# A change to a kernel

A Trainium2 kernel in Tile for eight cores. Each change is traced through the code before it is run; then its result is given, and at the end why.

## The inputs

From the reference program:

~~~python
kernel_name = 'mk_rec_standalone_d1_rec_r8_756f7b'
_drawn_inputs = setup_float32
def setup_float32(seed: int=0):
    np.random.seed(seed)
    _w = jnp.asarray
    def _rec_inputs():
        import jax
        import jax.numpy as jnp
        _rk = jax.random.key(0)
        r_x = -7.10856e-05 + 0.999911 * jax.random.normal(jax.random.fold_in(_rk, 1), (512, 512, 64), jnp.float32)
        return r_x
    r_x = _rec_inputs()
    def _L0_rec_setup():
        import jax, jax.numpy as jnp
        import numpy as np
        B, DIM, C = (256, 512, 64)
        INTER = DIM // 4
        EPS = 1e-05
        key = jax.random.key(0)
        ks = jax.random.split(key, 14)
        def n(k, shape, scale=0.05):
            return jax.random.normal(k, shape, dtype=jnp.float32) * scale
        return {'x': jax.random.normal(ks[0], (B, DIM, C), dtype=jnp.float32), 'W1': n(ks[1], (C, INTER, DIM)), 'b1': n(ks[2], (C, INTER)), 'g1': 1.0 + n(ks[3], (C, INTER)), 'be1': n(ks[4], (C, INTER)), 'm1': n(ks[5], (C, INTER)), 'v1': jax.random.uniform(ks[6], (C, INTER), dtype=jnp.float32, minval=0.5, maxval=1.5), 'W2': n(ks[7], (C, DIM, INTER)), 'b2': n(ks[8], (C, DIM)), 'g2': 1.0 + n(ks[9], (C, DIM)), 'be2': n(ks[10], (C, DIM)), 'm2': n(ks[11], (C, DIM)), 'v2': jax.random.uniform(ks[12], (C, DIM), dtype=jnp.float32, minval=0.5, maxval=1.5)}
    _L0_rec_all = _L0_rec_setup()
    _L0_rec_in = {k: v for k, v in _L0_rec_all.items() if k in ('W1', 'b1', 'g1', 'be1', 'm1', 'v1', 'W2', 'b2', 'g2', 'be2', 'm2', 'v2')}
    del _L0_rec_all
    return {'r_x': r_x, 'L0_rec_W1': _L0_rec_in['W1'], 'L0_rec_b1': _L0_rec_in['b1'], 'L0_rec_g1': _L0_rec_in['g1'], 'L0_rec_be1': _L0_rec_in['be1'], 'L0_rec_m1': _L0_rec_in['m1'], 'L0_rec_v1': _L0_rec_in['v1'], 'L0_rec_W2': _L0_rec_in['W2'], 'L0_rec_b2': _L0_rec_in['b2'], 'L0_rec_g2': _L0_rec_in['g2'], 'L0_rec_be2': _L0_rec_in['be2'], 'L0_rec_m2': _L0_rec_in['m2'], 'L0_rec_v2': _L0_rec_in['v2']}
def setup_float32(seed=0):
    import zlib
    import numpy as np
    out = dict(_drawn_inputs(seed))
    spreads = {}
    factors = {'L0_rec_b1': 5.659,
     'L0_rec_g1': 4.965,
     'L0_rec_be1': 5.899,
     'L0_rec_m1': 5.697,
     'L0_rec_g2': 200.0,
     'L0_rec_be2': 24.268,
     'L0_rec_v2': 21.836}
    for name, (base, spread) in spreads.items():
        noise = np.random.default_rng([zlib.crc32(name.encode()), seed]).standard_normal(out[name].shape)
        drawn = base * np.exp(spread * noise) if base else spread * noise
        out[name] = jnp.asarray(drawn.astype(out[name].dtype))
    for name, factor in factors.items():
        out[name] = (out[name] * factor).astype(out[name].dtype)
    return out
def setup_inputs():
    return {k: jnp.asarray(v).astype(jnp.bfloat16) for k, v in setup_float32(0).items()}
~~~

## The kernel

This version passes the check below.

~~~python
from contextlib import ExitStack
from concourse import bass, mybir
from concourse.kernels.custom_comms.operand import get_peer_info
from concourse.libnrt import ArmIdentity
from concourse.masks import make_identity
BF = mybir.dt.bfloat16
F32 = mybir.dt.float32
ACT = mybir.ActivationFunctionType
ALU = mybir.AluOpType
EPS = 1e-5
AXES = ("core_a", "core_b", "hbm")
def input_shard_spec():
    spec = {"r_x": (None, None, AXES)}
    for n in ("W1", "W2"):
        spec["L0_rec_" + n] = (AXES, None, None)
    for n in ("b1", "g1", "be1", "m1", "v1", "b2", "g2", "be2", "m2", "v2"):
        spec["L0_rec_" + n] = (AXES, None)
    return spec
def kernel(tc, ins, outs):
    nc = tc.nc
    pid = nc.partition_id()
    x = ins["r_x"]
    p = {k[len("L0_rec_"):]: v for k, v in ins.items() if k != "r_x"}
    out = outs[0]
    NC = 8
    NJ = 4
    NQ = 4
    NSLOT = 3
    by_logical = {}
    for k in range(128):
        a = ArmIdentity(k, n=128)
        by_logical[a.logical] = a
    with ExitStack() as es:
        const = es.enter_context(tc.tile_pool(name="const", bufs=1))
        raw = es.enter_context(tc.tile_pool(name="raw", bufs=5))
        work = es.enter_context(tc.tile_pool(name="work", bufs=2))
        ypool = es.enter_context(tc.tile_pool(name="ypool", bufs=3))
        opool = es.enter_context(tc.tile_pool(name="opool", bufs=4))
        tp = es.enter_context(tc.psum_pool(name="tp", bufs=3))
        hp = es.enter_context(tc.psum_pool(name="hp", bufs=2))
        yp = es.enter_context(tc.psum_pool(name="yp", bufs=3))
        recv = [const.tile([128, 7, 128, 8], BF, name=f"recv{s}") for s in range(NSLOT)]
        W1n = raw.tile([128, NC, 512], BF, name="W1n", tag="raw")
        W2n = raw.tile([128, NQ, NC, 128], BF, name="W2n", tag="raw")
        xn = []
        w1v = p["W1"][:, :, :].rearrange("c i d -> i c d")
        nc.sync.dma_start(out=W1n[:, 0:4, :], in_=w1v[:, 0:4, :])
        nc.sync.dma_start(out=W1n[:, 4:8, :], in_=w1v[:, 4:8, :])
        x0 = raw.tile([128, 512, NC], BF, name="x0", tag="raw")
        nc.scalar.dma_start(out=x0[:, 0:256, :], in_=x[0:128, 0:256, :])
        nc.scalar.dma_start(out=x0[:, 256:512, :], in_=x[0:128, 256:512, :])
        prm = const.tile([40, 5, 128], BF, name="prm")
        order = ("v", "g", "b", "m", "be")
        for n, nm in enumerate(order):
            nc.gpsimd.dma_start(
                out=prm[0:32, n, :], in_=p[nm + "2"][:, :].flatten().rearrange("(r e) -> r e", e=128)
            )
            nc.scalar.dma_start(out=prm[32:40, n, :], in_=p[nm + "1"][:, :])
        w2v = p["W2"][:, :, :].rearrange("c (q d) i -> d q c i", d=128)
        for q in range(NQ):
            nc.sync.dma_start(out=W2n[:, q, :, :], in_=w2v[:, q, :, :])
        xn.append(x0)
        for j in range(1, NJ):
            xj = raw.tile([128, 512, NC], BF, name=f"x{j}", tag="raw")
            nc.sync.dma_start(out=xj[:], in_=x[j * 128:(j + 1) * 128, :, :])
            xn.append(xj)
        ident = const.tile([128, 128], BF, name="ident")
        make_identity(nc, ident[:])
        identf = const.tile([128, 128], F32, name="identf")
        nc.vector.tensor_copy(identf[:], ident[:])
        ones = const.tile([2, 128], BF, name="ones")
        nc.vector.memset(ones[:], 1.0)
        st = const.tile([40, 2, 128], F32, name="st")
        tmp = const.tile([40, 128], F32, name="tmpf")
        epsc = const.tile([40, 1], F32, name="epsc")
        nc.vector.memset(epsc[:], EPS)
        nc.scalar.activation(tmp[:], prm[:, 0, :], ACT.Sqrt, bias=epsc[:])
        rs = const.tile([40, 128], F32, name="rs")
        nc.vector.reciprocal(rs[:], tmp[:])
        nc.vector.tensor_tensor(st[:, 0, :], rs[:], prm[:, 1, :], op=ALU.mult)
        nc.vector.tensor_tensor(tmp[:], prm[:, 2, :], prm[:, 3, :], op=ALU.subtract)
        nc.vector.tensor_tensor(tmp[:], tmp[:], st[:, 0, :], op=ALU.mult)
        nc.vector.tensor_tensor(st[:, 1, :], tmp[:], prm[:, 4, :], op=ALU.add)
        hilo = const.tile([32, 2, 128], BF, name="hilo")
        nc.vector.tensor_copy(hilo[:, 0, :], st[0:32, 1, :])
        nc.vector.tensor_tensor(hilo[:, 1, :], st[0:32, 1, :], hilo[:, 0, :], op=ALU.subtract)
        t2 = const.tile([2, NC, 512], BF, name="t2")
        for n in range(2):
            nc.scalar.dma_start(
                out=t2[n:n + 1, :, :].rearrange("o c (q d) -> o (c q) d", d=128), in_=hilo[:, n, :]
            )
        pst = hp.tile([128, 2, 40], F32, name="pst", tag="h")
        for n in range(2):
            nc.tensor.transpose(pst[:, n, :], st[:, n, :], identf[0:40, 0:40])
        stT = const.tile([128, 2, 40], F32, name="stT")
        nc.vector.tensor_copy(stT[:], pst[:])
        W1T = const.tile([128, NC, 4, 128], BF, name="W1T")
        W2T = const.tile([128, NQ, NC, 128], BF, name="W2T")
        W2s = const.tile([128, NQ, NC, 128], BF, name="W2s")
        def w1_pair(c0):
            t = tp.tile([128, 2, 4, 128], BF, name="w1t", tag="tp")
            for c in range(2):
                for k in range(4):
                    nc.tensor.transpose(t[:, c, k, :], W1n[:, c0 + c, k * 128:(k + 1) * 128], ident[:])
            nc.vector.tensor_copy(W1T[:, c0:c0 + 2, :, :], t[:])
        def w2_block(q):
            for c in range(NC):
                s = stT[:, 0, c * 4 + q:c * 4 + q + 1]
                if q == 0:
                    nc.vector.tensor_scalar_mul(W2s[:, q, c, :], W2n[:, q, c, :], s)
                else:
                    nc.scalar.activation(W2s[:, q, c, :], W2n[:, q, c, :], ACT.Copy, scale=s)
            t = tp.tile([128, NC, 128], BF, name="w2t", tag="tp")
            for c in range(NC):
                nc.tensor.transpose(t[:, c, :], W2s[:, q, c, :], ident[:])
            nc.vector.tensor_copy(W2T[:, q, :, :], t[:])
        def x_pair(j, xT, c0):
            t = tp.tile([128, 2, 4, 128], BF, name="xt", tag="tp")
            for c in range(2):
                for k in range(4):
                    nc.tensor.transpose(t[:, c, k, :], xn[j][:, k * 128:(k + 1) * 128, c0 + c], ident[:])
            nc.vector.tensor_copy(xT[:, c0:c0 + 2, :, :], t[:])
        def hidden(xT, hT, c0):
            ph = hp.tile([128, 4, 128], F32, name="ph", tag="h")
            for c in range(4):
                for k in range(4):
                    nc.tensor.matmul(
                        ph[:, c, :], W1T[:, c0 + c, k, :], xT[:, c0 + c, k, :], start=(k == 0), stop=(k == 3)
                    )
            for c in range(4):
                cc = 32 + c0 + c
                nc.scalar.activation(
                    hT[:, c0 + c, :], ph[:, c, :], ACT.Relu,
                    bias=stT[:, 1, cc:cc + 1], scale=stT[:, 0, cc:cc + 1],
                )
        def second(hT, y, q):
            for c0 in (0, 4):
                py = yp.tile([128, 4, 128], F32, name="py", tag="y")
                nc.tensor.matmul(
                    py[:], ones[:], t2[:, c0:c0 + 4, q * 128:(q + 1) * 128], start=True, stop=False
                )
                for c in range(4):
                    nc.tensor.matmul(
                        py[:, c, :], hT[:, c0 + c, :], W2T[:, q, c0 + c, :], start=False, stop=(c == 3)
                    )
                nc.scalar.activation(
                    y[:, q, :, c0:c0 + 4].rearrange("p d c -> p c d"), py[:], ACT.Sigmoid
                )
        ys = {}
        def compute(j):
            xT = work.tile([128, NC, 4, 128], BF, name="xT", tag="xT")
            hT = work.tile([128, NC, 128], BF, name="hT", tag="hT")
            y = ypool.tile([128, NQ, 128, NC], BF, name="y", tag="y")
            ys[j] = y
            for c0 in (0, 4):
                for cc in (c0, c0 + 2):
                    if j == 0:
                        w1_pair(cc)
                    x_pair(j, xT, cc)
                hidden(xT, hT, c0)
            for q in range(NQ):
                if j == 0:
                    w2_block(q)
                second(hT, y, q)
        cc = es.enter_context(
            tc.collective(
                replica_groups=[list(range(8))], shared_outs=[r[:] for r in recv], sems=16 + NSLOT
            )
        )
        got, credits = cc.sems[:16], cc.sems[16:]
        def exchange(k):
            j, q = divmod(k, NQ)
            s = k % NSLOT
            credit = credits[s]
            for arm in tc.SwitchCoreId([mybir.EngineType.Pool], n=128):
                rank = arm.logical % 8
                base = arm.logical - rank
                if rank == 0:
                    if k == 0:
                        cc.wait_entry_barrier(synchronizes=[recv[0][:]])
                    if k >= NSLOT:
                        for r in range(1, 8):
                            to = by_logical[base + r].pa
                            info = get_peer_info(arm.pa, to)
                            cc.remote_sem_update(
                                credit, pid=to.pnc, routing_id=to.rid,
                                dma_engine_mask=info.peer_dma_mask & -info.peer_dma_mask,
                                release=[recv[s][:]],
                            )
                    cc.wait_inc(got[k], inc_total(arm, base), acquire=[recv[s][:]])
                else:
                    if k >= NSLOT:
                        cc.wait_inc(credit, 1, acquire=[recv[s][:]], block_collective=True)
                    to = by_logical[base].pa
                    info = get_peer_info(arm.pa, to)
                    cc.remote_dma(
                        recv[s][:, rank - 1, :, :].rearrange("p d c -> p (d c)"),
                        ys[j][:, q, :, :].rearrange("p d c -> p (d c)"),
                        remote_sem=got[k], pid=to.pnc, routing_id=to.rid,
                        dma_engine_mask=info.peer_dma_mask,
                    )
        def inc_total(arm, base):
            return sum(
                get_peer_info(by_logical[base + r].pa, arm.pa).peer_dma_mask.bit_count() for r in range(1, 8)
            )
        def assemble(k):
            j, q = divmod(k, NQ)
            s = k % NSLOT
            with tc.If(pid == 0):
                for half in range(2):
                    d = slice(half * 64, half * 64 + 64)
                    o = opool.tile([128, 64, 64], BF, name="o", tag="o")
                    nc.vector.tensor_copy(o[:, :, 0:8], ys[j][:, q, d, :])
                    nc.vector.tensor_copy(
                        o[:, :, 8:64].rearrange("p d (r c) -> p r d c", c=8), recv[s][:, :, d, :]
                    )
                    d0 = q * 128 + half * 64
                    nc.sync.dma_start(out=out[j * 128:(j + 1) * 128, d0:d0 + 64, :], in_=o[:])
        compute(0)
        compute(1)
        for k in range(16):
            exchange(k)
            assemble(k)
            if k == 3:
                compute(2)
            if k == 7:
                compute(3)
~~~

## The check

Each version is built for the chip and then run in the instruction-level simulator with its race detector on. The run must end, and the outputs must be finite and agree with the reference within bounds. A version can fail by a data race, a semaphore race, a deadlock, NaN or inf, wrong values, a read of memory that it has not written, or a refusal by the build. The simulator fills memory that was never written with NaN and refuses most reads of bytes that still belong to an earlier tile. Tile gives a tile its slot at its first write; tiles of one tag take their slots in the order in which the code first writes them, while other ready work may be reordered; a deadlock over slots is found when the kernel is built.

## Change 1, to the kernel above

~~~diff
--- before.py
+++ after.py
@@ -18,116 +18,120 @@
     return spec
 def kernel(tc, ins, outs):
     nc = tc.nc
-    pid = nc.partition_id()
+    ET = mybir.EngineType
+    pid = nc.partition_id(engines=[ET.SP, ET.DVE])
     x = ins["r_x"]
     p = {k[len("L0_rec_"):]: v for k, v in ins.items() if k != "r_x"}
     out = outs[0]
     NC = 8
     NJ = 4
     NQ = 4
-    NSLOT = 3
-    by_logical = {}
-    for k in range(128):
-        a = ArmIdentity(k, n=128)
-        by_logical[a.logical] = a
+    NSLOT = 5
+    NCH = NJ * NQ
+    arms = [ArmIdentity(k, n=128) for k in range(128)]
+    by_logical = {a.logical: a for a in arms}
+    def credit_table():
+        rows = []
+        for a in arms:
+            row, used = [], 0
+            if a.logical % 8 == 0:
+                for r in (4, 5, 6, 7, 1, 2, 3):
+                    to = by_logical[a.logical + r]
+                    free = get_peer_info(a.pa, to.pa).peer_dma_mask & ~used
+                    bit = free & -free
+                    used |= bit
+                    row.append((int(to), bit.bit_length() - 1))
+            rows.append(tuple(row))
+        return tuple(rows)
+    table = credit_table()
     with ExitStack() as es:
         const = es.enter_context(tc.tile_pool(name="const", bufs=1))
-        raw = es.enter_context(tc.tile_pool(name="raw", bufs=5))
+        raw = es.enter_context(tc.tile_pool(name="raw", bufs=4))
         work = es.enter_context(tc.tile_pool(name="work", bufs=2))
-        ypool = es.enter_context(tc.tile_pool(name="ypool", bufs=3))
-        opool = es.enter_context(tc.tile_pool(name="opool", bufs=4))
+        ypool = es.enter_context(tc.tile_pool(name="ypool", bufs=5))
+        opool = es.enter_context(tc.tile_pool(name="opool", bufs=3))
         tp = es.enter_context(tc.psum_pool(name="tp", bufs=3))
         hp = es.enter_context(tc.psum_pool(name="hp", bufs=2))
         yp = es.enter_context(tc.psum_pool(name="yp", bufs=3))
         recv = [const.tile([128, 7, 128, 8], BF, name=f"recv{s}") for s in range(NSLOT)]
         W1n = raw.tile([128, NC, 512], BF, name="W1n", tag="raw")
+        xn = [raw.tile([128, 512, NC], BF, name="x0", tag="raw")]
         W2n = raw.tile([128, NQ, NC, 128], BF, name="W2n", tag="raw")
-        xn = []
-        w1v = p["W1"][:, :, :].rearrange("c i d -> i c d")
-        nc.sync.dma_start(out=W1n[:, 0:4, :], in_=w1v[:, 0:4, :])
-        nc.sync.dma_start(out=W1n[:, 4:8, :], in_=w1v[:, 4:8, :])
-        x0 = raw.tile([128, 512, NC], BF, name="x0", tag="raw")
-        nc.scalar.dma_start(out=x0[:, 0:256, :], in_=x[0:128, 0:256, :])
-        nc.scalar.dma_start(out=x0[:, 256:512, :], in_=x[0:128, 256:512, :])
         prm = const.tile([40, 5, 128], BF, name="prm")
-        order = ("v", "g", "b", "m", "be")
-        for n, nm in enumerate(order):
-            nc.gpsimd.dma_start(
-                out=prm[0:32, n, :], in_=p[nm + "2"][:, :].flatten().rearrange("(r e) -> r e", e=128)
-            )
-            nc.scalar.dma_start(out=prm[32:40, n, :], in_=p[nm + "1"][:, :])
-        w2v = p["W2"][:, :, :].rearrange("c (q d) i -> d q c i", d=128)
-        for q in range(NQ):
-            nc.sync.dma_start(out=W2n[:, q, :, :], in_=w2v[:, q, :, :])
-        xn.append(x0)
-        for j in range(1, NJ):
-            xj = raw.tile([128, 512, NC], BF, name=f"x{j}", tag="raw")
-            nc.sync.dma_start(out=xj[:], in_=x[j * 128:(j + 1) * 128, :, :])
-            xn.append(xj)
         ident = const.tile([128, 128], BF, name="ident")
         make_identity(nc, ident[:])
+        w1v = p["W1"][:, :, :].rearrange("c i d -> i c d")
+        w2v = p["W2"][:, :, :].rearrange("c (q d) i -> d q c i", d=128)
+        def load_w1(c0):
+            nc.sync.dma_start(out=W1n[:, c0:c0 + 2, :], in_=w1v[:, c0:c0 + 2, :])
+        def load_w2(q):
+            nc.sync.dma_start(out=W2n[:, q, :, :], in_=w2v[:, q, :, :])
+        with tc.manual_schedule(engines={ET.SP, ET.Activation}):
+            for n, nm in enumerate(("v", "g", "b", "m", "be")):
+                nc.scalar.dma_start(out=prm[32:40, n, :], in_=p[nm + "1"][:, :])
+                nc.gpsimd.dma_start(
+                    out=prm[0:32, n, :], in_=p[nm + "2"][:, :].flatten().rearrange("(r e) -> r e", e=128)
+                )
+            nc.sync.dma_start(out=xn[0][:, 0:256, :], in_=x[0:128, 0:256, :])
+            nc.sync.dma_start(out=xn[0][:, 256:512, :], in_=x[0:128, 256:512, :])
+            load_w1(0)
+            load_w1(2)
+            load_w2(0)
+            load_w1(4)
+            load_w1(6)
+            for q in range(1, NQ):
+                load_w2(q)
         identf = const.tile([128, 128], F32, name="identf")
-        nc.vector.tensor_copy(identf[:], ident[:])
-        ones = const.tile([2, 128], BF, name="ones")
-        nc.vector.memset(ones[:], 1.0)
+        sel = const.tile([32, NQ, 128], BF, name="sel")
+        mask = const.tile([32, NC], BF, name="mask")
+        selc = const.tile([32, NQ], BF, name="selc")
+        epsc = const.tile([40, 1], F32, name="epsc")
         st = const.tile([40, 2, 128], F32, name="st")
+        sq = const.tile([40, 128], F32, name="sq")
         tmp = const.tile([40, 128], F32, name="tmpf")
-        epsc = const.tile([40, 1], F32, name="epsc")
-        nc.vector.memset(epsc[:], EPS)
-        nc.scalar.activation(tmp[:], prm[:, 0, :], ACT.Sqrt, bias=epsc[:])
         rs = const.tile([40, 128], F32, name="rs")
-        nc.vector.reciprocal(rs[:], tmp[:])
-        nc.vector.tensor_tensor(st[:, 0, :], rs[:], prm[:, 1, :], op=ALU.mult)
-        nc.vector.tensor_tensor(tmp[:], prm[:, 2, :], prm[:, 3, :], op=ALU.subtract)
-        nc.vector.tensor_tensor(tmp[:], tmp[:], st[:, 0, :], op=ALU.mult)
-        nc.vector.tensor_tensor(st[:, 1, :], tmp[:], prm[:, 4, :], op=ALU.add)
         hilo = const.tile([32, 2, 128], BF, name="hilo")
-        nc.vector.tensor_copy(hilo[:, 0, :], st[0:32, 1, :])
-        nc.vector.tensor_tensor(hilo[:, 1, :], st[0:32, 1, :], hilo[:, 0, :], op=ALU.subtract)
-        t2 = const.tile([2, NC, 512], BF, name="t2")
-        for n in range(2):
-            nc.scalar.dma_start(
-                out=t2[n:n + 1, :, :].rearrange("o c (q d) -> o (c q) d", d=128), in_=hilo[:, n, :]
-            )
-        pst = hp.tile([128, 2, 40], F32, name="pst", tag="h")
-        for n in range(2):
-            nc.tensor.transpose(pst[:, n, :], st[:, n, :], identf[0:40, 0:40])
+        t2 = const.tile([32, 2, NC, 128], BF, name="t2")
         stT = const.tile([128, 2, 40], F32, name="stT")
-        nc.vector.tensor_copy(stT[:], pst[:])
         W1T = const.tile([128, NC, 4, 128], BF, name="W1T")
         W2T = const.tile([128, NQ, NC, 128], BF, name="W2T")
-        W2s = const.tile([128, NQ, NC, 128], BF, name="W2s")
+        warm = const.tile([128, 512], BF, name="warm")
+        dmy = const.tile([40, 1], F32, name="dmy")
         def w1_pair(c0):
             t = tp.tile([128, 2, 4, 128], BF, name="w1t", tag="tp")
             for c in range(2):
                 for k in range(4):
                     nc.tensor.transpose(t[:, c, k, :], W1n[:, c0 + c, k * 128:(k + 1) * 128], ident[:])
             nc.vector.tensor_copy(W1T[:, c0:c0 + 2, :, :], t[:])
-        def w2_block(q):
+        def w2_scale(q, eng):
             for c in range(NC):
-                s = stT[:, 0, c * 4 + q:c * 4 + q + 1]
-                if q == 0:
-                    nc.vector.tensor_scalar_mul(W2s[:, q, c, :], W2n[:, q, c, :], s)
-                else:
-                    nc.scalar.activation(W2s[:, q, c, :], W2n[:, q, c, :], ACT.Copy, scale=s)
+                s = stT[:, 0, c * NQ + q:c * NQ + q + 1]
+                eng.tensor_scalar_mul(W2n[:, q, c, :], W2n[:, q, c, :], s)
+        def w2_turn(q):
             t = tp.tile([128, NC, 128], BF, name="w2t", tag="tp")
             for c in range(NC):
-                nc.tensor.transpose(t[:, c, :], W2s[:, q, c, :], ident[:])
+                nc.tensor.transpose(t[:, c, :], W2n[:, q, c, :], ident[:])
             nc.vector.tensor_copy(W2T[:, q, :, :], t[:])
-        def x_pair(j, xT, c0):
-            t = tp.tile([128, 2, 4, 128], BF, name="xt", tag="tp")
+        def x_part(j, xT, c0, k0, act=False):
+            t = tp.tile([128, 4, 2, 128], BF, name="xt", tag="tp")
+            for c in range(4):
+                for k in range(2):
+                    d = slice((k0 + k) * 128, (k0 + k + 1) * 128)
+                    nc.tensor.transpose(t[:, c, k, :], xn[j][:, d, c0 + c], ident[:])
+            if act:
+                nc.scalar.copy(xT[:, :, k0:k0 + 2, :], t[:])
+            else:
+                nc.vector.tensor_copy(xT[:, :, k0:k0 + 2, :], t[:])
+        def hidden_mm(xT, c0):
+            ph = hp.tile([128, 2, 128], F32, name="ph", tag="h")
             for c in range(2):
                 for k in range(4):
-                    nc.tensor.transpose(t[:, c, k, :], xn[j][:, k * 128:(k + 1) * 128, c0 + c], ident[:])
-            nc.vector.tensor_copy(xT[:, c0:c0 + 2, :, :], t[:])
-        def hidden(xT, hT, c0):
-            ph = hp.tile([128, 4, 128], F32, name="ph", tag="h")
-            for c in range(4):
-                for k in range(4):
                     nc.tensor.matmul(
-                        ph[:, c, :], W1T[:, c0 + c, k, :], xT[:, c0 + c, k, :], start=(k == 0), stop=(k == 3)
+                        ph[:, c, :], W1T[:, c0 + c, k, :], xT[:, c0 % 4 + c, k, :], start=(k == 0), stop=(k == 3)
                     )
-            for c in range(4):
+            return ph
+        def hidden_act(ph, hT, c0):
+            for c in range(2):
                 cc = 32 + c0 + c
                 nc.scalar.activation(
                     hT[:, c0 + c, :], ph[:, c, :], ACT.Relu,
@@ -136,92 +140,157 @@
         def second(hT, y, q):
             for c0 in (0, 4):
                 py = yp.tile([128, 4, 128], F32, name="py", tag="y")
-                nc.tensor.matmul(
-                    py[:], ones[:], t2[:, c0:c0 + 4, q * 128:(q + 1) * 128], start=True, stop=False
-                )
+                for n in range(2):
+                    nc.tensor.matmul(py[:], sel[:, q, :], t2[:, n, c0:c0 + 4, :], start=(n == 0), stop=False)
                 for c in range(4):
                     nc.tensor.matmul(
                         py[:, c, :], hT[:, c0 + c, :], W2T[:, q, c0 + c, :], start=False, stop=(c == 3)
                     )
-                nc.scalar.activation(
-                    y[:, q, :, c0:c0 + 4].rearrange("p d c -> p c d"), py[:], ACT.Sigmoid
-                )
+                d = slice(q % 2 * 128, q % 2 * 128 + 128)
+                nc.scalar.activation(y[:, d, c0:c0 + 4].rearrange("p d c -> p c d"), py[:], ACT.Sigmoid)
         ys = {}
-        def compute(j):
-            xT = work.tile([128, NC, 4, 128], BF, name="xT", tag="xT")
-            hT = work.tile([128, NC, 128], BF, name="hT", tag="hT")
-            y = ypool.tile([128, NQ, 128, NC], BF, name="y", tag="y")
-            ys[j] = y
-            for c0 in (0, 4):
-                for cc in (c0, c0 + 2):
-                    if j == 0:
-                        w1_pair(cc)
-                    x_pair(j, xT, cc)
-                hidden(xT, hT, c0)
-            for q in range(NQ):
-                if j == 0:
-                    w2_block(q)
-                second(hT, y, q)
+        def new_y(j, h):
+            ys[j, h] = ypool.tile([128, 256, NC], BF, name="y", tag="y")
+            return ys[j, h]
         cc = es.enter_context(
             tc.collective(
-                replica_groups=[list(range(8))], shared_outs=[r[:] for r in recv], sems=16 + NSLOT
+                replica_groups=[list(range(8))], shared_outs=[r[:] for r in recv], sems=NCH + 1 + NSLOT
             )
         )
-        got, credits = cc.sems[:16], cc.sems[16:]
-        def exchange(k):
+        got, credits = cc.sems[:NCH + 1], cc.sems[NCH + 1:]
+        def inc_total(arm, base):
+            return sum(
+                get_peer_info(by_logical[base + r].pa, arm.pa).peer_dma_mask.bit_count() for r in range(1, 8)
+            )
+        def send(k, d0, nd, sem):
             j, q = divmod(k, NQ)
             s = k % NSLOT
-            credit = credits[s]
-            for arm in tc.SwitchCoreId([mybir.EngineType.Pool], n=128):
+            for arm in tc.SwitchCoreId([ET.Pool], n=128):
                 rank = arm.logical % 8
                 base = arm.logical - rank
                 if rank == 0:
-                    if k == 0:
+                    if k == 0 and d0 == 0:
                         cc.wait_entry_barrier(synchronizes=[recv[0][:]])
                     if k >= NSLOT:
-                        for r in range(1, 8):
-                            to = by_logical[base + r].pa
-                            info = get_peer_info(arm.pa, to)
-                            cc.remote_sem_update(
-                                credit, pid=to.pnc, routing_id=to.rid,
-                                dma_engine_mask=info.peer_dma_mask & -info.peer_dma_mask,
-                                release=[recv[s][:]],
-                            )
-                    cc.wait_inc(got[k], inc_total(arm, base), acquire=[recv[s][:]])
+                        cc.wait_inc(credits[s], 1, block_collective=True)
+                    cc.wait_inc(sem, inc_total(arm, base), acquire=[recv[s][:, :, d0:d0 + nd, :]])
                 else:
                     if k >= NSLOT:
-                        cc.wait_inc(credit, 1, acquire=[recv[s][:]], block_collective=True)
+                        cc.wait_inc(credits[s], 1, acquire=[recv[s][:]], block_collective=True)
                     to = by_logical[base].pa
                     info = get_peer_info(arm.pa, to)
+                    dy = q % 2 * 128 + d0
                     cc.remote_dma(
-                        recv[s][:, rank - 1, :, :].rearrange("p d c -> p (d c)"),
-                        ys[j][:, q, :, :].rearrange("p d c -> p (d c)"),
-                        remote_sem=got[k], pid=to.pnc, routing_id=to.rid,
+                        recv[s][:, rank - 1, d0:d0 + nd, :].rearrange("p d c -> p (d c)"),
+                        ys[j, q // 2][:, dy:dy + nd, :].rearrange("p d c -> p (d c)"),
+                        remote_sem=sem, pid=to.pnc, routing_id=to.rid,
                         dma_engine_mask=info.peer_dma_mask,
                     )
-        def inc_total(arm, base):
-            return sum(
-                get_peer_info(by_logical[base + r].pa, arm.pa).peer_dma_mask.bit_count() for r in range(1, 8)
-            )
-        def assemble(k):
+        def assemble(k, half):
             j, q = divmod(k, NQ)
             s = k % NSLOT
             with tc.If(pid == 0):
-                for half in range(2):
-                    d = slice(half * 64, half * 64 + 64)
-                    o = opool.tile([128, 64, 64], BF, name="o", tag="o")
-                    nc.vector.tensor_copy(o[:, :, 0:8], ys[j][:, q, d, :])
-                    nc.vector.tensor_copy(
-                        o[:, :, 8:64].rearrange("p d (r c) -> p r d c", c=8), recv[s][:, :, d, :]
-                    )
-                    d0 = q * 128 + half * 64
-                    nc.sync.dma_start(out=out[j * 128:(j + 1) * 128, d0:d0 + 64, :], in_=o[:])
-        compute(0)
-        compute(1)
-        for k in range(16):
-            exchange(k)
-            assemble(k)
+                d = slice(half * 64, half * 64 + 64)
+                dy = q % 2 * 128 + half * 64
+                o = opool.tile([128, 64, 64], BF, name="o", tag="o")
+                nc.vector.tensor_copy(o[:, :, 0:8], ys[j, q // 2][:, dy:dy + 64, :])
+                nc.vector.tensor_copy(
+                    o[:, :, 8:64].rearrange("p d (r c) -> p r d c", c=8), recv[s][:, :, d, :]
+                )
+                d0 = q * 128 + half * 64
+                nc.sync.dma_start(out=out[j * 128:(j + 1) * 128, d0:d0 + 64, :], in_=o[:])
+        xT = [work.tile([128, 4, 4, 128], BF, name="xT", tag="xT") for _ in range(2)]
+        hT = work.tile([128, NC, 128], BF, name="hT", tag="hT")
+        y0 = new_y(0, 0)
+        with tc.manual_schedule(engines={ET.PE, ET.DVE, ET.Activation}):
+            nc.vector.memset(warm[:], 0.0)
+            nc.vector.memset(epsc[:], EPS)
+            nc.scalar.activation(dmy[:], epsc[:], ACT.Sqrt)
+            nc.vector.tensor_copy(identf[:], ident[:])
+            nc.vector.tensor_reduce(
+                mask[:], ident[0:32, 0:32].rearrange("r (c q) -> r c q", q=NQ), axis=mybir.AxisListType.X, op=ALU.max
+            )
+            nc.vector.tensor_reduce(
+                selc[:], ident[0:32, 0:32].rearrange("r (c q) -> r q c", q=NQ), axis=mybir.AxisListType.X, op=ALU.max
+            )
+            nc.vector.tensor_copy(sel[:], selc[:, :, None].to_broadcast([32, NQ, 128]))
+            wp = yp.tile([128, 512], F32, name="wp", tag="y")
+            for _ in range(9):
+                nc.tensor.matmul(wp[:], warm[:, 0:128], warm[:], start=True, stop=True)
+            x_part(0, xT[0], 0, 0)
+            x_part(0, xT[1], 4, 0, act=True)
+            nc.scalar.activation(sq[:], prm[:, 0, :], ACT.Sqrt, bias=epsc[:])
+            nc.scalar.preload_act_table(ACT.Sigmoid)
+            x_part(0, xT[0], 0, 2)
+            x_part(0, xT[1], 4, 2, act=True)
+            w1_pair(0)
+            w1_pair(2)
+            nc.vector.reciprocal(rs[:], sq[:])
+            nc.vector.tensor_tensor(st[:, 0, :], rs[:], prm[:, 1, :], op=ALU.mult)
+            nc.vector.tensor_tensor(tmp[:], prm[:, 2, :], prm[:, 3, :], op=ALU.subtract)
+            nc.vector.tensor_tensor(tmp[:], tmp[:], st[:, 0, :], op=ALU.mult)
+            nc.vector.tensor_tensor(st[:, 1, :], tmp[:], prm[:, 4, :], op=ALU.add)
+            nc.vector.tensor_copy(hilo[:, 0, :], st[0:32, 1, :])
+            nc.vector.tensor_tensor(hilo[:, 1, :], st[0:32, 1, :], hilo[:, 0, :], op=ALU.subtract)
+            for n in range(2):
+                nc.vector.tensor_tensor(
+                    t2[:, n, :, :], hilo[:, n:n + 1, :].to_broadcast([32, NC, 128]),
+                    mask[:, :, None].to_broadcast([32, NC, 128]), op=ALU.mult,
+                )
+            ph0 = hidden_mm(xT[0], 0)
+            pst = yp.tile([128, 2, 40], F32, name="pst", tag="y")
+            for n in range(2):
+                nc.tensor.transpose(pst[:, n, :], st[:, n, :], identf[0:40, 0:40])
+            nc.vector.tensor_copy(stT[:], pst[:])
+            w2_scale(0, nc.gpsimd)
+            hidden_act(ph0, hT, 0)
+            hidden_act(hidden_mm(xT[0], 2), hT, 2)
+            w1_pair(4)
+            hidden_act(hidden_mm(xT[1], 4), hT, 4)
+            w2_turn(0)
+            w1_pair(6)
+            hidden_act(hidden_mm(xT[1], 6), hT, 6)
+            second(hT, y0, 0)
+            for q in range(1, NQ):
+                w2_scale(q, nc.vector)
+                w2_turn(q)
+                if q == 2:
+                    y0 = new_y(0, 1)
+                second(hT, y0, q)
+        def load_x(j):
+            t = raw.tile([128, 512, NC], BF, name=f"x{j}", tag="raw")
+            nc.sync.dma_start(out=t[:], in_=x[j * 128:(j + 1) * 128, :, :])
+            xn.append(t)
+        for j in range(1, NJ):
+            load_x(j)
+        def block(j):
+            hT = work.tile([128, NC, 128], BF, name="hT", tag="hT")
+            for c0 in (0, 4):
+                xT = work.tile([128, 4, 4, 128], BF, name="xT", tag="xT")
+                x_part(j, xT, c0, 0)
+                x_part(j, xT, c0, 2)
+                for c in (c0, c0 + 2):
+                    hidden_act(hidden_mm(xT, c), hT, c)
+            for q in range(NQ):
+                if q % 2 == 0:
+                    y = new_y(j, q // 2)
+                second(hT, y, q)
+        send(0, 0, 64, got[NCH])
+        send(0, 64, 64, got[0])
+        for k in range(1, NQ):
+            send(k, 0, 128, got[k])
+        assemble(0, 0)
+        assemble(0, 1)
+        block(1)
+        for k in range(1, NCH):
+            if k >= NQ:
+                send(k, 0, 128, got[k])
+            if k + NSLOT - 1 < NCH:
+                s = (k - 1) % NSLOT
+                cc.remote_sem_update_broadcast(credits[s], signals=table, release=[recv[s][:]])
+            assemble(k, 0)
+            assemble(k, 1)
             if k == 3:
-                compute(2)
+                block(2)
             if k == 7:
-                compute(3)
+                block(3)
~~~

### Trace

1. Hunks in order.
- `pid` is limited to SP and DVE; NSLOT goes 3→5; a `table` of credit signals is added.
- Pools: raw 5→4, ypool 3→5 half-size y tiles, opool 4→3.
- Loads are reordered under `manual_schedule`. New constants: `sel`, `mask`, `selc`, `sq`, `warm`, `dmy`. `t2` is now [32,2,8,128]; `W2s` is gone.
- `w2_scale` works in place, with q=0 on Pool. `x_part` covers 4 channels by 2 blocks. `ph` covers 2 channels.
- `second` takes its bias through `sel`/`t2` and writes half y tiles.
- `exchange` becomes `send`, with 17 got semaphores and 5 credits, and rank 0 also waits on a credit. Credits go out by `remote_sem_update_broadcast`.
- Block 0 is written out in a fixed order; blocks 1 to 3 go through `block`.

2. Space per partition.
- recv 5·14336=71680; raw 4·8192=32768; xT 2·4096=8192; hT 2·2048=4096; y 5·4096=20480; o 3·8192=24576.
- Constants: W1T and W2T 16384, t2 4096, about 7 KB more.
- The total is near 189 KB, far below the 208 KiB usable. PSUM has 3+2+3 tiles of at most 2 KiB, which is eight banks. Space closes.

3. Does the new bias give the same numbers? `prm[0:32]` row r is c·4+q. `mask` reduces ident as `r (c q) -> r c q`, so mask[r,c]=1 for r//4=c. `selc` through `r q c` gives 1 for r%4=q. `t2[r,n,c,:]` is hilo[r,n,:] where r//4=c, else 0.
- The matmul over 32 rows of `sel[:, q, :]` leaves only r=4c+q, the right row. n=0 starts and n=1 adds the residual, 512 columns in one bank. The later matmuls use `start=False` and add where bits are set. Right values.
- The reductions to bf16 use max on 0 and 1, so nothing is rounded.

4. Indices of x and W1. Tile t is [128,4,2,128], copied to `xT[:, :, k0:k0+2, :]`; calls with k0=0 and 2 fill all four blocks. `hidden_mm(xT[1], 6)` reads `c0 % 4 + c`, i.e. 2 and 3, channels 6 and 7 of the half loaded with c0=4. W1T pairs 0,2,4,6 are each written before their hidden layer. Closed.

5. In-place W2. `tensor_scalar_mul(W2n[:, q, c, :], W2n[:, q, c, :], s)` is elementwise with s=stT[:,0,c·4+q], the old column. Pool touches only SBUF here; stT is SBUF, copied out of `pst` by DVE. `w2_turn` reads after it through tracked dependencies. Legal.

6. Can the fixed order lock?
- PE: warm, four x parts, w1 0 and 2, ph0, pst, ph2, w1 4, ph4, w2 turn 0, w1 6, ph6, second.
- DVE: its x copies, w1 copies, the st chain, `stT`, w1 4, w2t, w1 6.
- ACT: dmy, x copy, sq, x copy, then the Relus, which need stT.
- tp has three slots: the fourth part waits on the first DVE copy, which precedes everything it could block. hp has two: ph4 waits on the Relu of ph0, which needs stT, which needs `pst`, earlier on PE. w2 turn 0 waits on Pool, which waits on stT, also earlier.
- yp: wp, pst, py; the next py takes wp's slot, whose only accessors are earlier PE matmuls. No cycle.

7. Pool tiles later. Raw: x0, W1n, W2n and x1 fill the four slots; x2 and x3 wait for tiles of block 0 whose readers are all written earlier. y: five slots hold (0,0),(0,1),(1,0),(1,1),(2,0). (2,1) replaces (0,0), last used at k=1, and is written after k=3. (3,0) and (3,1) replace (0,1) and (1,0), last used at k=3 and k=5, written after k=7. No slot cycle.

8. First sends. Chunk 0 is split: `got[16]` for d 0..63, `got[0]` for 64..127, each waited to `inc_total`. The two halves cannot meet each other's wait. Each half is acquired by its own region, and `dy` picks the matching columns. The other chunks use their own got[k].

9. Credits. Iteration k, from 1 to 11, releases slot (k−1)%5 after `assemble(k-1, 1)`; send(k+4) uses that slot. k=1 releases slot 0 for send 5; k=6 slot 0 for send 10; k=11 slot 0 for send 15. That is eleven releases and eleven waiting sends. A second credit for a slot follows the assembly of data sent after the first, so increments on a peer cannot mix.

10. Rank 0 now runs `cc.wait_inc(credits[s], 1, block_collective=True)`, while its row lists only r=4,5,6,7,1,2,3. Who raises rank 0's own credit? The table names no signal to itself. Previously `remote_sem_update` on rank 0 was paired with no such wait. The broadcast's body is not printed, so whether it also raises the issuer's semaphore is undecided here, and the Trainium skill does not say. If it does not, rank 0 stops at send(5) and peers later starve for credits. The wait carries no acquire, unlike the peers', so it protects no data; it fits an increment arising locally with each broadcast, one per wait, eleven of each.

11. Signals per row pick `free & -free` from each peer's mask outside `used`, so each of the seven uses its own engine. The masks are not printed. Each peer gets one increment and waits for 1, as before.

12. `tc.If(pid == 0)` contains only DVE copies and SP DMAs, and those are the two engines given to `partition_id`. The `o` tile is filled in columns 0:8 and 8:64 before its DMA.

13. Cross-core order. Rank 0's DVE may sit at assemble(0) before block 1's copies. Peers' first five chunks need no credit, and sends 0 to 3 read only their own block 0. The credit for send 5 comes once chunk 0 is assembled. No cycle between cores in the printed lines, apart from the question of step 10.

14. Arithmetic, slots, orders and credit counts all close. The riskiest new access is a peer's overwrite of `recv[s]` at send(5), closed by `release=[recv[s][:]]` after `assemble(0, 1)` and the peer's credit wait with `block_collective=True`. The one open point is rank 0's own credit. Its one-to-one pairing with the broadcasts makes a pass likelier; otherwise it hangs. The forecast is a pass, with a deadlock as the main alternative.

Verdict before the run: it passes the check (chance of passing: 63 in 100).

### Result

The version passed the check.

## Why change 1 passed

A near version read memory that it had not written, or went out of bounds:

~~~text
concourse.bass_interp.WorkerFailure: Worker process crashed during simulation: 6 (exit code 1)
Worker 6 raised RuntimeError: Attempt to read data for sbuf tensor y_461 (id: 37) accessed memory that's uninitialized
~~~

From that version to this one:

~~~diff
--- before.py
+++ after.py
@@ -255,7 +255,7 @@
                 w2_scale(q, nc.vector)
                 w2_turn(q)
-                second(hT, y0 if q < 2 else new_y(0, 1), q)
                 if q == 2:
-                    y0 = ys[0, 1]
+                    y0 = new_y(0, 1)
+                second(hT, y0, q)
         def load_x(j):
             t = raw.tile([128, 512, NC], BF, name=f"x{j}", tag="raw")
~~~

The change splits each y tile in two: `ypool.tile([128, 256, NC], ...)` holds two chunks, and `second` fills one half through `d = slice(q % 2 * 128, q % 2 * 128 + 128)`. The riskiest point is block 0, where the code decides when `new_y(0, 1)` opens. Here it opens once, under `if q == 2:`. The same `y0` then takes columns 0:128 at q=2 and 128:256 at q=3, and `ys[0, 1]` names that one tile.

The near version had `second(hT, y0 if q < 2 else new_y(0, 1), q)`. At q=3 this opened a second tile and rebound `ys[0, 1]` to it, with only columns 128:256 written. `send(2, 0, 128, got[2])` reads `ys[j, q // 2][:, dy:dy + nd, :]` with dy=0, so columns 0:128 of the new tile. The message fits: worker 6 read `y_461`, uninitialized. That send is likely the reader, since the message names only the tensor.

The deciding rule comes from the check and the message: for a read such as this send's, bytes must be written, under the name that is read, before the read. `block` keeps it by the guard `if q % 2 == 0:`. On a chip the present version is not run.

The trace in hindsight. The forecast was right, but the trace passed over the place that mattered. Step 7 counted one slot each for (0,0) and (0,1) and followed their reuse, yet no step asked whether both halves of `ys[0, 1]` are written into one tile before send(2) and send(3).

Recounted: 17 and 5 semaphores, releases at k=1 to 11, waiting sends 5 to 15, and the y slot reuse all hold.

Step 10 rested on the unprinted broadcast body. The pass settles in the simulator that rank 0's blocking credit wait is met, though not by which mechanism. Step 11's "each of the seven uses its own engine" rested on unprinted masks.

To carry over. When a change splits a tile into halves filled by successive loop trips, check that the allocation runs once per pair and that the dictionary entry read later names the tile both trips wrote.
